# A change to a kernel

A Trainium2 kernel in raw Bass. Each change is traced through the code before it is run; then its result is given, and at the end why.

## The inputs

The reference program's inputs, by name, type and shape:

~~~text
x: float32 [4096, 256]
adj: float32 [4096, 4096]
L0_gnn_W: float32 [256, 256]
L0_gnn_b: float32 [256]
L1_gnn_weight: float32 [256, 256]
L2_gnn_weight: float32 [256, 256]
L2_gnn_bias: float32 [256]
~~~

## The kernel

This version passes the check below.

~~~python
import concourse.bass as bass
from concourse import mybir
from contextlib import ExitStack
P = 128
F32 = mybir.dt.float32
F16 = mybir.dt.float16
I32 = mybir.dt.int32
ALU = mybir.AluOpType
ACT = mybir.ActivationFunctionType
AX = mybir.AxisListType
RMAX = bass.bass_isa.ReduceOp.max
LN_EPS = 1e-5
ATTN_EPS = 1e-8
NORM_EPS = 1e-8
HEAD_EPS = 1e-12
ASC = 2.0 ** 14
VSC = 16.0
EXPONENT_BITS = 0x7F800000
SEMS = """w_loaded b_loaded bias_loaded wmax_part wmax_all p2_clamped p2_masked p2_inv thr_step scaled_w
ident_zero ident_f ident_16 ones_set half_set
deg_zero part_sum at_ready0 acc_done0 y_saved row_saved deg_added
cnt_ready cnt_step deg_step f0_ready cnt1_ready dinv_ready s1_ready r3_clamped r3_ready f3_a f3_b f3_c f3_ready
relu1 epi_done1 acc_done1 x_biased
sumsq_ready ss_clamped inv_ready hn_ready tn_done hnhi_ready hnt_ready s_done exp_done p_done phi_done p_ready
pv_done rden_ready rsc_ready epi_done2 acc_done3 epi_done3 out_stored x1_ready""".split()
PREP_SEMS = "bn_done aggr_done var_ready rstd_ready xn_ready tp_done ht_ready o_done s_ready hi_ready val_ready".split()
def since(eng, sem, count):
    if isinstance(count, int) and count <= 0:
        return
    eng.wait_ge(sem, count)
def steps(eng, n, unroll, lag, body):
    head = -(-(lag + 2) // unroll) * unroll
    for k in range(head):
        body(k, k % unroll, lambda d, k=k: 0 <= k - d < n)
    if n > head:
        with eng.Fori(head, n - unroll + 1, unroll) as k0:
            for u in range(unroll):
                body(k0 + u, u, lambda d: True)
    for k in range(max(n, head), n + lag):
        body(k, k % unroll, lambda d, k=k: 0 <= k - d < n)
def gnn_kernel(nc, x, adj, w0, b0, w1, w2, bias2, out):
    N, D = x.shape
    NB = N // P
    C = D // P
    GB = 4
    NG = NB // GB
    TQ = 8
    NQ = NB // TQ
    assert D == 256 and N % 512 == 0
    x_v = x.rearrange("(t p) d -> p t d", p=P)
    adj_v = adj.rearrange("(t p) j -> t p j", p=P)
    out_v = out.rearrange("(t p) d -> t p d", p=P)
    at_dram = nc.dram_tensor("at_dram", (NB, P, N), F16, kind="Internal").ap()
    with ExitStack() as ctx:
        def sb(name, shape, dt):
            return ctx.enter_context(nc.sbuf_tensor(name, shape, dt))
        sem = {n: ctx.enter_context(nc.semaphore(n)) for n in SEMS}
        prep = [{n: ctx.enter_context(nc.semaphore(f"{n}_{l}")) for n in PREP_SEMS} for l in range(4)]
        x_loaded = [ctx.enter_context(nc.semaphore(f"x_loaded{i}")) for i in range(4)]
        adj_loaded = [ctx.enter_context(nc.semaphore(f"adj_loaded{i}")) for i in range(2)]
        tq_done = ctx.enter_context(nc.semaphore("tq_done"))
        at_stored = [ctx.enter_context(nc.semaphore(f"at_stored{i}")) for i in range(2)]
        a1_loaded = [ctx.enter_context(nc.semaphore(f"a1_loaded{i}")) for i in range(4)]
        a2_loaded = [ctx.enter_context(nc.semaphore(f"a2_loaded{i}")) for i in range(2)]
        a3_loaded = [ctx.enter_context(nc.semaphore(f"a3_loaded{i}")) for i in range(4)]
        xs = sb("xs", [P, NB, D], F32)
        HW = D + 2
        val_hi = [sb(f"val_hi{i}", [P, NB, HW], F16) for i in range(2)]
        val_lo = [sb(f"val_lo{i}", [P, NB, D], F16) for i in range(2)]
        hnt = sb("hnt", [P, 2, C, N], F16)
        y0 = hnt[:, :, :, :].rearrange("p a c n -> p (a c n)").bitcast(F32).rearrange("p (t d) -> p t d", d=D)
        ring = sb("ring", [P, 8 * N], F16)
        stage = [ring[:, i * 2 * N:(i + 1) * 2 * N].bitcast(F32) for i in range(2)]
        at16 = [ring[:, (4 + i) * N:(5 + i) * N] for i in range(2)]
        b0_bc = ring[:, 6 * N:6 * N + 2 * D].bitcast(F32)
        slot1 = [ring[:, i * N:(i + 1) * N] for i in range(4)]
        slot3 = [ring[:, (4 + i) * N:(5 + i) * N] for i in range(4)]
        group = [ring[:, 4 * N:8 * N].rearrange("p (b j i) -> p b j i", b=GB, i=P),
                 ring[:, 0:4 * N].rearrange("p (b j i) -> p b j i", b=GB, i=P)]
        w_all = sb("w_all", [P, 3 * C * D], F32)
        w = w_all[:, :].rearrange("p (l c d) -> p l c d", l=3, c=C)
        e_t = [w_all[:, i * 512:(i + 1) * 512] for i in range(2)]
        p_t = w_all[:, 1024:1536]
        xns = sb("xns", [P, 2 * D], F32)
        xn = [xns[:, i * D:(i + 1) * D] for i in range(2)]
        hs = sb("hs", [P, 4 * D], F32)
        ht = [hs[:, i * D:(i + 1) * D] for i in range(2)]
        s32 = [hs[:, (2 + i) * D:(3 + i) * D] for i in range(2)]
        p_hi = [hs[:, i * 256:(i + 1) * 256].bitcast(F16) for i in range(2)]
        p_lo = [hs[:, (2 + i) * 256:(3 + i) * 256].bitcast(F16) for i in range(2)]
        bias_bc = sb("bias_bc", [P, D], F32)
        ident_f = sb("ident_f", [P, P], F32)
        ident_16 = sb("ident_16", [P, P], F16)
        small = sb("small", [P, 320], F32)
        taken = [0]
        def col(n):
            taken[0] += n
            return small[:, taken[0] - n:taken[0]]
        deg = col(NB)
        part = col(NB)
        row = col(NB)
        f0 = col(NB)
        dinv = col(NB)
        s1 = col(NB)
        f3 = col(NB)
        half = col(NB)
        bn = [col(6) for _ in range(2)]
        mv = [col(2) for _ in range(2)]
        ve = [col(1) for _ in range(2)]
        rstd = [col(1) for _ in range(2)]
        ss = [col(1) for _ in range(2)]
        ssm = [col(1) for _ in range(2)]
        inv = [col(1) for _ in range(2)]
        rden = col(GB)
        rsc = col(GB)
        wpart = col(4)
        wmax = col(4)
        p2 = col(3)
        p2i = col(3)
        thr = col(1)
        carrier = col(1)
        cnt = part
        tmp = deg
        assert taken[0] <= 320
        ps = ctx.enter_context(nc.psum_tensor("ps", [P, 8, 512], F32))
        block = ctx.enter_context(nc.Block())
        @block.sync
        def _(sp):
            for l, wl in enumerate((w0, w1, w2)):
                sp.dma_start(w[:, l, :, :], wl.rearrange("(c p) d -> p c d", p=P)).then_inc(sem["w_loaded"], 16)
            sp.dma_start(b0_bc, b0.partition_broadcast(P)).then_inc(sem["b_loaded"], 16)
            for i in range(4):
                q = NB // 4
                sp.dma_start(xs[:, i * q:(i + 1) * q, :], x_v[:, i * q:(i + 1) * q, :]).then_inc(x_loaded[i], 16)
            sp.dma_start(bias_bc[:, :], bias2.partition_broadcast(P)).then_inc(sem["bias_loaded"], 16)
            def load_and_store(k, u, live):
                if live(0):
                    since(sp, tq_done, (k - 1) * NQ)
                    sp.dma_start(stage[u], adj_v[k, :, :]).then_inc(adj_loaded[u], 16)
                if live(2):
                    sp.wait_ge(sem["at_ready0"], (k - 1) * NQ)
                    sp.dma_start(at_dram[k - 2, :, :], at16[u]).then_inc(at_stored[u], 16)
            steps(sp, NB, 2, 2, load_and_store)
            for i in range(2):
                sp.wait_ge(at_stored[i], NB // 2 * 16)
            sp.wait_ge(sem["acc_done0"], NB)
            sp.wait_ge(sem["deg_added"], NB)
            def load1(k, u, live):
                since(sp, sem["acc_done1"], k - 3)
                sp.dma_start(slot1[u], at_dram[k, :, :]).then_inc(a1_loaded[u], 16)
                if isinstance(k, int) and k == 3:
                    sp.dma_start(group[0], at_dram[0:GB, :, :].rearrange("b p (j i) -> p b j i", i=P)).then_inc(a2_loaded[0], 16)
            steps(sp, NB, 4, 0, load1)
            sp.wait_ge(sem["acc_done1"], NB)
            sp.dma_start(group[1], at_dram[GB:2 * GB, :, :].rearrange("b p (j i) -> p b j i", i=P)).then_inc(a2_loaded[1], 16)
            with sp.Fori(2, NG - 1, 2) as g0:
                for u in range(2):
                    sp.wait_ge(sem["p_done"], (g0 + u - 1) * NB)
                    src = at_dram.rearrange("(g b) p (j i) -> g p b j i", b=GB, i=P)[g0 + u, :, :, :, :]
                    sp.dma_start(group[u], src).then_inc(a2_loaded[u], 16)
            sp.wait_ge(sem["p_done"], (NG - 1) * NB)
            def load3(k, u, live):
                since(sp, sem["acc_done3"], k - 3)
                sp.dma_start(slot3[u], at_dram[k, :, :]).then_inc(a3_loaded[u], 16)
            steps(sp, NB, 4, 0, load3)
        @block.gpsimd
        def _(pool):
            pool.memset(ident_f[:, :], 0.0).then_inc(sem["ident_zero"], 1)
            pool.memset(ident_16[:, :], 0.0).then_inc(sem["ident_zero"], 1)
            pool.memset(half, -0.5).then_inc(sem["half_set"], 1)
            for i in range(2):
                pool.memset(val_hi[i][:, :, D:D + 1], 1.0).then_inc(sem["ones_set"], 1)
            pool.wait_ge(sem["ident_zero"], 2)
            pool.affine_select(out=ident_f[:, :], in_=ident_f[:, :], compare_op=ALU.not_equal, fill=1.0,
                               base=0, pattern=[[-1, P]], channel_multiplier=1).then_inc(sem["ident_f"], 1)
            pool.affine_select(out=ident_16[:, :], in_=ident_16[:, :], compare_op=ALU.not_equal, fill=ASC,
                               base=0, pattern=[[-1, P]], channel_multiplier=1).then_inc(sem["ident_16"], 1)
            pool.wait_ge(sem["wmax_part"], 4)
            pool.partition_all_reduce(wmax, wpart, P, RMAX).then_inc(sem["wmax_all"], 1)
            pool.wait_ge(sem["half_set"], 1)
            def rstds(l):
                def body(k, u, live):
                    pool.wait_ge(prep[l]["var_ready"], k + 1)
                    nc.gpsimd.tensor_tensor(rstd[u], ve[u], half[:, 0:1], ALU.pow).then_inc(prep[l]["rstd_ready"], 1)
                return body
            steps(pool, NB, 2, 0, rstds(0))
            pool.wait_ge(sem["cnt1_ready"], 1)
            nc.gpsimd.tensor_tensor(dinv, dinv, half, ALU.pow).then_inc(sem["dinv_ready"], 1)
            pool.wait_ge(sem["r3_clamped"], 1)
            nc.gpsimd.tensor_tensor(f3, f3, half, ALU.pow).then_inc(sem["r3_ready"], 1)
            steps(pool, NB, 2, 0, rstds(1))
            def powers2(k, u, live):
                rstds(2)(k, u, live)
                pool.wait_ge(sem["ss_clamped"], k + 1)
                nc.gpsimd.tensor_tensor(inv[u], ssm[u], half[:, 0:1], ALU.pow).then_inc(sem["inv_ready"], 1)
            steps(pool, NB, 2, 0, powers2)
            steps(pool, NB, 2, 0, rstds(3))
        def carry_wait():
            nc.vector.memset(carrier, 0.0)
        def stats(dve, l, k, u, scale=1.0):
            s = prep[l]
            carry_wait()
            nc.vector.bn_stats(bn[u], xs[:, k, :]).then_inc(s["bn_done"], 1)
            dve.wait_ge(s["bn_done"], k + 1)
            carry_wait()
            nc.vector.bn_aggr(mv[u], bn[u]).then_inc(s["aggr_done"], 1)
            dve.wait_ge(s["aggr_done"], k + 1)
            nc.vector.tensor_scalar(ve[u], mv[u][:, 1:2], scale, LN_EPS * scale, ALU.mult, ALU.add).then_inc(s["var_ready"], 1)
        def normalize(dve, l, k, u):
            s = prep[l]
            dve.wait_ge(s["rstd_ready"], k + 1)
            if l < 3:
                since(dve, s["tp_done"], k - 1)
            nc.vector.tensor_scalar(xn[u], xs[:, k, :], mv[u][:, 0:1], rstd[u],
                                    ALU.subtract, ALU.mult).then_inc(s["xn_ready"], 1)
        def low_part(dve, l, k, u):
            s = prep[l]
            dve.wait_ge(s["hi_ready"], k + 1)
            nc.vector.tensor_tensor(val_lo[l % 2][:, k, :], s32[u], val_hi[l % 2][:, k, 0:D],
                                    ALU.subtract).then_inc(s["val_ready"], 1)
        @block.vector
        def _(dve):
            nc.vector.memset(deg, 0.0).then_inc(sem["deg_zero"], 1)
            dve.wait_ge(sem["w_loaded"], 48)
            for l in range(3):
                nc.vector.tensor_reduce(wpart[:, l:l + 1], w[:, l, :, :], AX.XY, ALU.max,
                                        apply_absolute_value=True).then_inc(sem["wmax_part"], 1)
            dve.wait_ge(sem["b_loaded"], 16)
            nc.vector.tensor_reduce(wpart[:, 3:4], b0_bc, AX.X, ALU.max,
                                    apply_absolute_value=True).then_inc(sem["wmax_part"], 1)
            dve.wait_ge(sem["wmax_all"], 1)
            nc.vector.tensor_tensor(wmax[:, 0:1], wmax[:, 0:1], wmax[:, 3:4], ALU.max).then_inc(sem["p2_clamped"], 1)
            dve.wait_ge(sem["p2_clamped"], 1)
            nc.vector.tensor_scalar(p2, wmax[:, 0:3], 2.0 ** -60, None, ALU.max).then_inc(sem["p2_clamped"], 1)
            dve.wait_ge(sem["p2_clamped"], 2)
            nc.vector.tensor_scalar(p2.bitcast(I32), p2.bitcast(I32), EXPONENT_BITS, None,
                                    ALU.bitwise_and).then_inc(sem["p2_masked"], 1)
            dve.wait_ge(sem["p2_masked"], 1)
            nc.vector.reciprocal(p2i, p2).then_inc(sem["p2_inv"], 1)
            dve.wait_ge(sem["p2_inv"], 1)
            nc.vector.tensor_scalar(thr, p2i[:, 2:3], NORM_EPS * VSC, None, ALU.mult).then_inc(sem["thr_step"], 1)
            dve.wait_ge(sem["thr_step"], 1)
            nc.vector.tensor_tensor(thr, thr, thr, ALU.mult).then_inc(sem["thr_step"], 1)
            for l in range(3):
                nc.vector.tensor_scalar(w[:, l, :, :], w[:, l, :, :], p2i[:, l:l + 1], VSC,
                                        ALU.mult, ALU.mult).then_inc(sem["scaled_w"], 1)
            nc.vector.tensor_scalar(b0_bc, b0_bc, p2i[:, 0:1], VSC, ALU.mult, ALU.mult).then_inc(sem["scaled_w"], 1)
            dve.wait_ge(sem["scaled_w"], 4)
            for i in range(4):
                dve.wait_ge(x_loaded[i], 16)
            def prep0(k, u, live):
                if live(0):
                    stats(dve, 0, k, u)
                if live(1):
                    normalize(dve, 0, k - 1, 1 - u)
                if live(2):
                    dve.wait_ge(prep[0]["o_done"], k - 1)
                    since(dve, prep[0]["hi_ready"], k - 3)
                    nc.vector.tensor_tensor(s32[u], ps[:, 6 + u, 0:D], b0_bc, ALU.add).then_inc(prep[0]["s_ready"], 1)
                    low_part(dve, 0, k - 2, u)
            steps(dve, NB, 2, 2, prep0)
            dve.wait_ge(sem["deg_zero"], 1)
            def sums0(k, u, live):
                if live(0):
                    since(dve, sem["deg_added"], k)
                    dve.wait_ge(sem["at_ready0"], (k + 1) * NQ)
                    nc.vector.tensor_reduce(part, at16[u].rearrange("p (j i) -> p j i", i=P),
                                            AX.X, ALU.add).then_inc(sem["part_sum"], 1)
                    dve.wait_ge(sem["part_sum"], k + 1)
                    nc.vector.tensor_tensor(deg, deg, part, ALU.add).then_inc(sem["deg_added"], 1)
                if live(1):
                    dve.wait_ge(sem["acc_done0"], k)
                    nc.vector.tensor_copy(y0[:, k - 1, :], ps[:, 5 - u, 0:D])
                    nc.vector.tensor_copy(row[:, bass.ds(k - 1, 1)], ps[:, 5 - u, D:D + 1]).then_inc(sem["y_saved"], 1)
            steps(dve, NB, 2, 1, sums0)
            dve.wait_ge(sem["deg_added"], NB)
            nc.vector.reciprocal(f0, deg).then_inc(sem["f0_ready"], 1)
            dve.wait_ge(sem["y_saved"], NB)
            nc.vector.tensor_scalar(dinv, row, 1.0 / ASC, 1.0, ALU.mult, ALU.add).then_inc(sem["cnt1_ready"], 1)
            nc.vector.tensor_scalar(cnt, row, 1.0 / ASC, None, ALU.mult).then_inc(sem["cnt_ready"], 1)
            dve.wait_ge(sem["cnt_ready"], 1)
            nc.vector.tensor_scalar(f3, cnt, HEAD_EPS ** 2, None, ALU.max).then_inc(sem["r3_clamped"], 1)
            dve.wait_ge(sem["f0_ready"], 1)
            nc.vector.tensor_scalar(f0, f0, p2[:, 0:1], 1.0 / VSC, ALU.mult, ALU.mult).then_inc(sem["f0_ready"], 1)
            dve.wait_ge(sem["dinv_ready"], 1)
            nc.vector.tensor_scalar(s1, dinv, p2[:, 1:2], 1.0 / (ASC * VSC), ALU.mult, ALU.mult).then_inc(sem["s1_ready"], 1)
            dve.wait_ge(sem["r3_ready"], 1)
            nc.vector.tensor_scalar(f3, f3, 1.0, None, ALU.add).then_inc(sem["f3_a"], 1)
            dve.wait_ge(sem["f3_a"], 1)
            nc.vector.tensor_tensor(tmp, cnt, f3, ALU.mult).then_inc(sem["f3_b"], 1)
            dve.wait_ge(sem["f3_b"], 1)
            nc.vector.reciprocal(tmp, tmp).then_inc(sem["f3_c"], 1)
            dve.wait_ge(sem["f3_c"], 1)
            nc.vector.scalar_tensor_tensor(f3, f3, 1.0 / (ASC * VSC), tmp, ALU.mult, ALU.mult).then_inc(sem["f3_ready"], 1)
            dve.wait_ge(sem["f0_ready"], 2)
            dve.wait_ge(sem["s1_ready"], 1)
            dve.wait_ge(sem["f3_ready"], 1)
            def prep1(k, u, live):
                if live(0):
                    nc.vector.scalar_tensor_tensor(xs[:, k, :], y0[:, k, :], f0[:, bass.ds(k, 1)], xs[:, k, :],
                                                   ALU.mult, ALU.add).then_inc(sem["x1_ready"], 1)
                    dve.wait_ge(sem["x1_ready"], k + 1)
                    stats(dve, 1, k, u)
                if live(1):
                    normalize(dve, 1, k - 1, 1 - u)
                if live(2):
                    dve.wait_ge(prep[1]["s_ready"], k - 1)
                    nc.vector.tensor_copy(val_hi[1][:, k - 2, 0:D], s32[u]).then_inc(prep[1]["hi_ready"], 1)
                    low_part(dve, 1, k - 2, u)
            steps(dve, NB, 2, 2, prep1)
            def layer1(k, u, live):
                if live(0):
                    dve.wait_ge(sem["acc_done1"], k + 1)
                    since(dve, sem["hn_ready"], k - 1)
                    nc.vector.tensor_scalar(xn[u], ps[:, u, 0:D], s1[:, bass.ds(k, 1)], 0.0,
                                            ALU.mult, ALU.max).then_inc(sem["relu1"], 1)
                    dve.wait_ge(sem["relu1"], k + 1)
                    nc.vector.tensor_tensor(xs[:, k, :], xs[:, k, :], xn[u], ALU.add).then_inc(sem["epi_done1"], 1)
                    dve.wait_ge(sem["epi_done1"], k + 1)
                    stats(dve, 2, k, u)
                    normalize(dve, 2, k, u)
                    dve.wait_ge(prep[2]["xn_ready"], k + 1)
                    nc.vector.tensor_tensor(xs[:, k, :], xs[:, k, :], bias_bc[:, :], ALU.add).then_inc(sem["x_biased"], 1)
                    dve.wait_ge(prep[2]["s_ready"], k + 1)
                    nc.vector.tensor_copy(val_hi[0][:, k, 0:D], s32[u]).then_inc(prep[2]["hi_ready"], 1)
                    dve.wait_ge(sem["sumsq_ready"], k + 1)
                    nc.vector.tensor_tensor(ssm[u], ss[u], thr, ALU.max).then_inc(sem["ss_clamped"], 1)
                    low_part(dve, 2, k, u)
                    dve.wait_ge(sem["inv_ready"], k + 1)
                    dve.wait_ge(prep[2]["val_ready"], k + 1)
                    nc.vector.tensor_scalar(s32[u], s32[u], inv[u], VSC, ALU.mult, ALU.mult).then_inc(sem["hn_ready"], 1)
                    dve.wait_ge(sem["hnhi_ready"], k + 1)
                    nc.vector.tensor_tensor(hnt[:, 1, :, bass.ds(k * P, P)], ps[:, 5, 0:D].rearrange("p (c i) -> p c i", c=C),
                                            hnt[:, 0, :, bass.ds(k * P, P)], ALU.subtract).then_inc(sem["hnt_ready"], 1)
            dve.wait_ge(sem["bias_loaded"], 16)
            dve.wait_ge(sem["thr_step"], 2)
            steps(dve, NB, 2, 0, layer1)
            def results2(g):
                dve.wait_ge(sem["pv_done"], (g + 1) * NB)
                for b in range(GB):
                    nc.vector.reciprocal(rden[:, b:b + 1], ps[:, b, D:D + 1]).then_inc(sem["rden_ready"], 1)
                dve.wait_ge(sem["rden_ready"], (g + 1) * GB)
                nc.vector.tensor_scalar(rsc, rden, p2[:, 2:3], 1.0 / VSC, ALU.mult, ALU.mult).then_inc(sem["rsc_ready"], 1)
                dve.wait_ge(sem["rsc_ready"], g + 1)
                for b in range(GB):
                    nc.vector.scalar_tensor_tensor(xs[:, g * GB + b, :], ps[:, b, 0:D], rsc[:, b:b + 1],
                                                   xs[:, g * GB + b, :], ALU.mult, ALU.add).then_inc(sem["epi_done2"], 1)
            def prep3(g, b):
                k, u, s = g * GB + b, b % 2, prep[3]
                dve.wait_ge(sem["epi_done2"], k + 2)
                stats(dve, 3, k, u, 1.0 / VSC ** 2)
                normalize(dve, 3, k, u)
                dve.wait_ge(s["xn_ready"], k + 1)
                nc.vector.tensor_scalar(val_hi[1][:, k, 0:D], xn[u], 0.0, None, ALU.max).then_inc(s["hi_ready"], 1)
                dve.wait_ge(s["hi_ready"], k + 1)
                nc.vector.scalar_tensor_tensor(val_lo[1][:, k, :], xn[u], 0.0, val_hi[1][:, k, 0:D],
                                               ALU.max, ALU.subtract).then_inc(s["val_ready"], 1)
            def attention(g, gu, first):
                dve.wait_ge(a2_loaded[gu], g * 8 + 16 - 8 * gu)
                for j in range(NB):
                    n, u = g * NB + j, j % 2
                    since(dve, sem["p_ready"], n)
                    dve.wait_ge(sem["exp_done"], n + 1)
                    nc.vector.scalar_tensor_tensor(p_t.rearrange("p (b i) -> p b i", i=P), group[gu][:, :, j, :],
                                                   ATTN_EPS * ASC, e_t[u].rearrange("p (b i) -> p b i", i=P),
                                                   ALU.add, ALU.mult).then_inc(sem["p_done"], 1)
                    if j >= 2:
                        dve.wait_ge(sem["pv_done"], n - 1)
                    dve.wait_ge(sem["p_done"], n + 1)
                    nc.vector.tensor_copy(p_hi[u], p_t).then_inc(sem["phi_done"], 1)
                    dve.wait_ge(sem["phi_done"], n + 1)
                    nc.vector.tensor_tensor(p_lo[u], p_t, p_hi[u], ALU.subtract).then_inc(sem["p_ready"], 1)
                    if j % 8 == 7 and not first:
                        prep3(g - 1, j // 8)
                results2(g)
            dve.sem_inc(sem["epi_done2"], 1)
            attention(0, 0, True)
            attention(1, 1, False)
            with dve.Fori(2, NG - 1, 2) as g0:
                for gu in range(2):
                    attention(g0 + gu, gu, False)
            for b in range(GB):
                prep3(NG - 1, b)
            def layer3(k, u, live):
                dve.wait_ge(sem["acc_done3"], k + 1)
                nc.vector.scalar_tensor_tensor(xs[:, k, :], ps[:, 4 + u, 0:D], f3[:, bass.ds(k, 1)], xs[:, k, :],
                                               ALU.mult, ALU.add).then_inc(sem["epi_done3"], 1)
            steps(dve, NB, 2, 0, layer3)
        @block.scalar
        def _(act):
            def relu(l, k, u, bank, lag):
                s = prep[l]
                act.wait_ge(s["tp_done"], k + 1)
                since(act, s["o_done"], k - 1)
                nc.scalar.activation(ht[u], ps[:, bank, 0:D], ACT.Relu).then_inc(s["ht_ready"], 1)
            def prep0(k, u, live):
                if live(0):
                    relu(0, k, u, 4 + u, 2)
                if live(1):
                    act.wait_ge(prep[0]["s_ready"], k)
                    nc.scalar.activation(val_hi[0][:, k - 1, 0:D], s32[1 - u], ACT.Copy).then_inc(prep[0]["hi_ready"], 1)
            steps(act, NB, 2, 1, prep0)
            def tiles0(k, u, live):
                for q in range(NQ):
                    act.wait_ge(tq_done, k * NQ + q + 1)
                    if q == 0:
                        since(act, sem["acc_done0"], k - 1)
                        since(act, sem["part_sum"], k - 1)
                        if not (isinstance(k, int) and k < 2):
                            act.wait_ge(at_stored[u], k * 8 - 8 * u)
                    nc.scalar.activation(at16[u][:, q * TQ * P:(q + 1) * TQ * P],
                                         ps[:, 2 * (q % 2):2 * (q % 2) + 2, :], ACT.Copy,
                                         scale=ASC).then_inc(sem["at_ready0"], 1)
            steps(act, NB, 2, 0, tiles0)
            def prep1(k, u, live):
                if live(0):
                    relu(1, k, u, 4 + u, 2)
                if live(1):
                    if isinstance(k, int) and k == 1:
                        act.wait_ge(sem["dinv_ready"], 1)
                    act.wait_ge(prep[1]["o_done"], k)
                    since(act, prep[1]["val_ready"], k - 2)
                    nc.scalar.activation(s32[1 - u], ps[:, 7 - u, 0:D], ACT.Copy,
                                         scale=dinv[:, bass.ds(k - 1, 1)]).then_inc(prep[1]["s_ready"], 1)
            steps(act, NB, 2, 1, prep1)
            def layer1(k, u, live):
                relu(2, k, u, 4, 1)
                act.wait_ge(prep[2]["o_done"], k + 1)
                since(act, sem["tn_done"], k - 1)
                nc.scalar.activation(s32[u], ps[:, 6, 0:D], ACT.Copy).then_inc(prep[2]["s_ready"], 1)
                act.wait_ge(prep[2]["s_ready"], k + 1)
                nc.scalar.activation(ps[:, 6, 0:D], ps[:, 6, 0:D], ACT.Square, accum_out=ss[u]).then_inc(sem["sumsq_ready"], 1)
                act.wait_ge(sem["tn_done"], k + 1)
                nc.scalar.activation(hnt[:, 0, :, bass.ds(k * P, P)], ps[:, 5, 0:D].rearrange("p (c i) -> p c i", c=C),
                                     ACT.Copy).then_inc(sem["hnhi_ready"], 1)
            steps(act, NB, 2, 0, layer1)
            def exps(k, u, live):
                act.wait_ge(sem["s_done"], k + 1)
                since(act, sem["p_done"], k - 1)
                nc.scalar.activation(e_t[u % 2], ps[:, 4 + u, :], ACT.Exp, scale=1.0 / VSC ** 2).then_inc(sem["exp_done"], 1)
            steps(act, NG * NB, 4, 0, exps)
            def store(k, u, live):
                act.wait_ge(sem["epi_done3"], k + 1)
                act.dma_start(out_v[k, :, :], xs[:, k, :]).then_inc(sem["out_stored"], 16)
            steps(act, NB, 2, 0, store)
            act.wait_ge(sem["out_stored"], NB * 16)
        @block.tensor
        def _(pe):
            def transposes(l, k, u, bank, lag):
                s = prep[l]
                pe.wait_ge(s["xn_ready"], k + 1)
                since(pe, s["ht_ready"], k - lag + 1)
                for c in range(C):
                    last = nc.tensor.transpose(ps[:, bank, c * P:(c + 1) * P], xn[u][:, c * P:(c + 1) * P], ident_f[:, :])
                last.then_inc(s["tp_done"], 1)
            def project(l, k, u, bank, free, freed):
                s = prep[l]
                pe.wait_ge(s["ht_ready"], k + 1)
                since(pe, free, freed)
                for c in range(C):
                    last = nc.tensor.matmul(ps[:, bank, 0:D], ht[u][:, c * P:(c + 1) * P], w[:, l, c, :],
                                            start=(c == 0), stop=(c == C - 1))
                last.then_inc(s["o_done"], 1)
            def prepare(l):
                def body(k, u, live):
                    if live(0):
                        transposes(l, k, u, 4 + u, 2)
                    if live(1):
                        project(l, k - 1, 1 - u, 7 - u, prep[l]["s_ready"], k - 2)
                return body
            def block_sum(bank, at, v, j, start, stop):
                nc.tensor.matmul(ps[:, bank, 0:D + 1], at, val_hi[v][:, j, 0:D + 1], start=start, stop=False)
                return nc.tensor.matmul(ps[:, bank, 0:D], at, val_lo[v][:, j, :], start=False, stop=stop)
            pe.wait_ge(sem["ident_f"], 1)
            pe.wait_ge(sem["scaled_w"], 4)
            steps(pe, NB, 2, 1, prepare(0))
            pe.wait_ge(prep[0]["val_ready"], NB)
            pe.wait_ge(sem["ones_set"], 2)
            def layer0(k, u, live):
                for q in range(NQ):
                    if live(0):
                        if q == 0:
                            pe.wait_ge(adj_loaded[u], k * 8 + 16 - 8 * u)
                        since(pe, sem["at_ready0"], k * NQ + q - 1)
                        for r in range(TQ):
                            j = q * TQ + r
                            last = nc.tensor.transpose(ps[:, 2 * (q % 2) + r // 4, (r % 4) * P:(r % 4 + 1) * P],
                                                       stage[u][:, j * P:(j + 1) * P], ident_f[:, :])
                        last.then_inc(tq_done, 1)
                    if live(1):
                        pe.wait_ge(sem["at_ready0"], (k - 1) * NQ + q + 1)
                        if q == 0:
                            since(pe, sem["y_saved"], k - 2)
                        for r in range(TQ):
                            j = q * TQ + r
                            last = block_sum(5 - u, at16[1 - u][:, j * P:(j + 1) * P], 0, j, j == 0, j == NB - 1)
                        if q == NQ - 1:
                            last.then_inc(sem["acc_done0"], 1)
            steps(pe, NB, 2, 1, layer0)
            steps(pe, NB, 2, 1, prepare(1))
            pe.wait_ge(prep[1]["val_ready"], NB)
            pe.wait_ge(sem["ident_16"], 1)
            def transpose_unit(k, u):
                pe.wait_ge(sem["hn_ready"], k + 1)
                since(pe, sem["hnt_ready"], k)
                for c in range(C):
                    last = nc.tensor.transpose(ps[:, 5, c * P:(c + 1) * P], s32[u][:, c * P:(c + 1) * P], ident_f[:, :])
                last.then_inc(sem["tn_done"], 1)
            def layer1(k, u4, live):
                u = u4 % 2
                if live(0):
                    pe.wait_ge(a1_loaded[u4], k * 4 + 16 - 4 * u4)
                    since(pe, sem["epi_done1"], k - 1)
                for j in range(NB):
                    if live(0):
                        block_sum(u, slot1[u4][:, j * P:(j + 1) * P], 1, j, j == 0, False)
                    if live(1):
                        if j == 14:
                            transposes(2, k - 1, 1 - u, 4, 1)
                        if j == 20:
                            project(2, k - 1, 1 - u, 6, sem["sumsq_ready"], k - 1)
                        if j == 30:
                            transpose_unit(k - 1, 1 - u)
                if live(0):
                    block_sum(u, ident_16[:, :], 1, k, False, True).then_inc(sem["acc_done1"], 1)
            steps(pe, NB, 4, 1, layer1)
            pe.wait_ge(sem["hnt_ready"], NB)
            pe.wait_ge(prep[2]["val_ready"], NB)
            def scores(g, j):
                n, bank = g * NB + j, 4 + j % 4
                if j >= 4:
                    pe.wait_ge(sem["exp_done"], n - 3)
                passes = [(0, 0), (0, 1), (1, 0)]
                for c in range(C):
                    for a, b in passes:
                        last = nc.tensor.matmul(ps[:, bank, :], hnt[:, a, c, j * P:(j + 1) * P],
                                                hnt[:, b, c, bass.ds(g * GB * P, GB * P)],
                                                start=(c == 0 and (a, b) == (0, 0)),
                                                stop=(c == C - 1 and (a, b) == (1, 0)))
                last.then_inc(sem["s_done"], 1)
            def weighted(g, j):
                n, u = g * NB + j, j % 2
                pe.wait_ge(sem["p_ready"], n + 1)
                if j == 0:
                    pe.wait_ge(sem["epi_done2"], g * GB + 1)
                for b in range(GB):
                    block_sum(b, p_hi[u][:, b * P:(b + 1) * P], 0, j, j == 0, False)
                    last = nc.tensor.matmul(ps[:, b, 0:D + 1], p_lo[u][:, b * P:(b + 1) * P], val_hi[0][:, j, 0:D + 1],
                                            start=False, stop=(j == NB - 1))
                last.then_inc(sem["pv_done"], 1)
            with pe.Fori(0, NG, 1) as g:
                scores(g, 0)
                scores(g, 1)
                for j in range(NB):
                    if j + 2 < NB:
                        scores(g, j + 2)
                    weighted(g, j)
            pe.wait_ge(prep[3]["val_ready"], NB)
            def layer3(k, u4, live):
                u = u4 % 2
                pe.wait_ge(a3_loaded[u4], k * 4 + 16 - 4 * u4)
                since(pe, sem["epi_done3"], k - 1)
                for j in range(NB):
                    last = block_sum(4 + u, slot3[u4][:, j * P:(j + 1) * P], 1, j, j == 0, j == NB - 1)
                last.then_inc(sem["acc_done3"], 1)
            steps(pe, NB, 4, 0, layer3)
_INS = ['x', 'adj', 'L0_gnn_W', 'L0_gnn_b', 'L1_gnn_weight', 'L2_gnn_weight', 'L2_gnn_bias']
def kernel(**inputs):
    import numpy as _np
    import concourse.bacc as _bacc
    from concourse import mybir as _mybir
    from concourse.bass_utils import run_bass_kernel_spmd as _run
    nc = _bacc.Bacc("TRN2", target_bir_lowering=False, num_devices=1)
    arrays, args = {}, []
    for name in _INS:
        a = _np.ascontiguousarray(inputs[name])
        arrays[f"in_{name}"] = a
        args.append(nc.dram_tensor(f"in_{name}", a.shape, _mybir.dt.from_np(a.dtype), kind="ExternalInput").ap())
    out = nc.dram_tensor("out", inputs["x"].shape, _mybir.dt.float32, kind="ExternalOutput").ap()
    gnn_kernel(nc, *args, out)
    r = _run(nc, [arrays], core_ids=[0])
    return r.results[0]["out"]
~~~

## The check

Each version is built for the chip and then run in the instruction-level simulator with its race detector on. The run must end, and the outputs must be finite and agree with the reference within bounds. A version can fail by a data race, a semaphore race, a deadlock, NaN or inf, wrong values, a read of memory that it has not written, or a refusal by the build. The simulator fills memory that was never written with NaN and refuses most reads of bytes that still belong to an earlier tile.

## Change 1, to the kernel above

~~~diff
--- before.py
+++ after.py
@@ -17,7 +17,7 @@
 VSC = 16.0
 EXPONENT_BITS = 0x7F800000
 SEMS = """w_loaded b_loaded bias_loaded wmax_part wmax_all p2_clamped p2_masked p2_inv thr_step scaled_w
-ident_zero ident_f ident_16 ones_set half_set
+ident_zero ident_f ident_16 one_16 cast_done ones_set half_set
 deg_zero part_sum at_ready0 acc_done0 y_saved row_saved deg_added
 cnt_ready cnt_step deg_step f0_ready cnt1_ready dinv_ready s1_ready r3_clamped r3_ready f3_a f3_b f3_c f3_ready
 relu1 epi_done1 acc_done1 x_biased
@@ -72,6 +72,7 @@
         ring = sb("ring", [P, 8 * N], F16)
         stage = [ring[:, i * 2 * N:(i + 1) * 2 * N].bitcast(F32) for i in range(2)]
         at16 = [ring[:, (4 + i) * N:(5 + i) * N] for i in range(2)]
+        cast16 = [ring[:, (6 + i) * N:(7 + i) * N] for i in range(2)]
         b0_bc = ring[:, 6 * N:6 * N + 2 * D].bitcast(F32)
         slot1 = [ring[:, i * N:(i + 1) * N] for i in range(4)]
         slot3 = [ring[:, (4 + i) * N:(5 + i) * N] for i in range(4)]
@@ -80,17 +81,18 @@
         w_all = sb("w_all", [P, 3 * C * D], F32)
         w = w_all[:, :].rearrange("p (l c d) -> p l c d", l=3, c=C)
         e_t = [w_all[:, i * 512:(i + 1) * 512] for i in range(2)]
-        p_t = w_all[:, 1024:1536]
-        xns = sb("xns", [P, 2 * D], F32)
-        xn = [xns[:, i * D:(i + 1) * D] for i in range(2)]
+        misc = sb("misc", [P, 3 * D], F32)
+        xn = [misc[:, i * D:(i + 1) * D] for i in range(2)]
+        bias_bc = misc[:, 2 * D:3 * D]
+        p_t = [w_all[:, 1024:1536], misc[:, D:3 * D]]
         hs = sb("hs", [P, 4 * D], F32)
         ht = [hs[:, i * D:(i + 1) * D] for i in range(2)]
         s32 = [hs[:, (2 + i) * D:(3 + i) * D] for i in range(2)]
         p_hi = [hs[:, i * 256:(i + 1) * 256].bitcast(F16) for i in range(2)]
         p_lo = [hs[:, (2 + i) * 256:(3 + i) * 256].bitcast(F16) for i in range(2)]
-        bias_bc = sb("bias_bc", [P, D], F32)
         ident_f = sb("ident_f", [P, P], F32)
         ident_16 = sb("ident_16", [P, P], F16)
+        one_16 = sb("one_16", [P, P], F16)
         small = sb("small", [P, 320], F32)
         taken = [0]
         def col(n):
@@ -132,10 +134,10 @@
             for i in range(4):
                 q = NB // 4
                 sp.dma_start(xs[:, i * q:(i + 1) * q, :], x_v[:, i * q:(i + 1) * q, :]).then_inc(x_loaded[i], 16)
-            sp.dma_start(bias_bc[:, :], bias2.partition_broadcast(P)).then_inc(sem["bias_loaded"], 16)
+            sp.dma_start(bias_bc, bias2.partition_broadcast(P)).then_inc(sem["bias_loaded"], 16)
             def load_and_store(k, u, live):
                 if live(0):
-                    since(sp, tq_done, (k - 1) * NQ)
+                    since(sp, sem["cast_done"], k - 1)
                     sp.dma_start(stage[u], adj_v[k, :, :]).then_inc(adj_loaded[u], 16)
                 if live(2):
                     sp.wait_ge(sem["at_ready0"], (k - 1) * NQ)
@@ -170,11 +172,14 @@
             pool.memset(half, -0.5).then_inc(sem["half_set"], 1)
             for i in range(2):
                 pool.memset(val_hi[i][:, :, D:D + 1], 1.0).then_inc(sem["ones_set"], 1)
-            pool.wait_ge(sem["ident_zero"], 2)
+            pool.memset(one_16[:, :], 0.0).then_inc(sem["ident_zero"], 1)
+            pool.wait_ge(sem["ident_zero"], 3)
             pool.affine_select(out=ident_f[:, :], in_=ident_f[:, :], compare_op=ALU.not_equal, fill=1.0,
                                base=0, pattern=[[-1, P]], channel_multiplier=1).then_inc(sem["ident_f"], 1)
             pool.affine_select(out=ident_16[:, :], in_=ident_16[:, :], compare_op=ALU.not_equal, fill=ASC,
                                base=0, pattern=[[-1, P]], channel_multiplier=1).then_inc(sem["ident_16"], 1)
+            pool.affine_select(out=one_16[:, :], in_=one_16[:, :], compare_op=ALU.not_equal, fill=1.0,
+                               base=0, pattern=[[-1, P]], channel_multiplier=1).then_inc(sem["one_16"], 1)
             pool.wait_ge(sem["wmax_part"], 4)
             pool.partition_all_reduce(wmax, wpart, P, RMAX).then_inc(sem["wmax_all"], 1)
             pool.wait_ge(sem["half_set"], 1)
@@ -262,17 +267,21 @@
             dve.wait_ge(sem["deg_zero"], 1)
             def sums0(k, u, live):
                 if live(0):
-                    since(dve, sem["deg_added"], k)
-                    dve.wait_ge(sem["at_ready0"], (k + 1) * NQ)
-                    nc.vector.tensor_reduce(part, at16[u].rearrange("p (j i) -> p j i", i=P),
+                    dve.wait_ge(adj_loaded[u], k * 8 + 16 - 8 * u)
+                    since(dve, tq_done, (k - 1) * NQ)
+                    nc.vector.tensor_copy(cast16[u], stage[u]).then_inc(sem["cast_done"], 1)
+                if live(1):
+                    since(dve, sem["deg_added"], k - 1)
+                    dve.wait_ge(sem["at_ready0"], k * NQ)
+                    nc.vector.tensor_reduce(part, at16[1 - u].rearrange("p (j i) -> p j i", i=P),
                                             AX.X, ALU.add).then_inc(sem["part_sum"], 1)
-                    dve.wait_ge(sem["part_sum"], k + 1)
+                    dve.wait_ge(sem["part_sum"], k)
                     nc.vector.tensor_tensor(deg, deg, part, ALU.add).then_inc(sem["deg_added"], 1)
-                if live(1):
-                    dve.wait_ge(sem["acc_done0"], k)
-                    nc.vector.tensor_copy(y0[:, k - 1, :], ps[:, 5 - u, 0:D])
-                    nc.vector.tensor_copy(row[:, bass.ds(k - 1, 1)], ps[:, 5 - u, D:D + 1]).then_inc(sem["y_saved"], 1)
-            steps(dve, NB, 2, 1, sums0)
+                if live(2):
+                    dve.wait_ge(sem["acc_done0"], k - 1)
+                    nc.vector.tensor_copy(y0[:, k - 2, :], ps[:, 4 + u, 0:D])
+                    nc.vector.tensor_copy(row[:, bass.ds(k - 2, 1)], ps[:, 4 + u, D:D + 1]).then_inc(sem["y_saved"], 1)
+            steps(dve, NB, 2, 2, sums0)
             dve.wait_ge(sem["deg_added"], NB)
             nc.vector.reciprocal(f0, deg).then_inc(sem["f0_ready"], 1)
             dve.wait_ge(sem["y_saved"], NB)
@@ -320,7 +329,7 @@
                     stats(dve, 2, k, u)
                     normalize(dve, 2, k, u)
                     dve.wait_ge(prep[2]["xn_ready"], k + 1)
-                    nc.vector.tensor_tensor(xs[:, k, :], xs[:, k, :], bias_bc[:, :], ALU.add).then_inc(sem["x_biased"], 1)
+                    nc.vector.tensor_tensor(xs[:, k, :], xs[:, k, :], bias_bc, ALU.add).then_inc(sem["x_biased"], 1)
                     dve.wait_ge(prep[2]["s_ready"], k + 1)
                     nc.vector.tensor_copy(val_hi[0][:, k, 0:D], s32[u]).then_inc(prep[2]["hi_ready"], 1)
                     dve.wait_ge(sem["sumsq_ready"], k + 1)
@@ -346,8 +355,9 @@
                     nc.vector.scalar_tensor_tensor(xs[:, g * GB + b, :], ps[:, b, 0:D], rsc[:, b:b + 1],
                                                    xs[:, g * GB + b, :], ALU.mult, ALU.add).then_inc(sem["epi_done2"], 1)
             def prep3(g, b):
-                k, u, s = g * GB + b, b % 2, prep[3]
+                k, u, s = g * GB + b, 0, prep[3]
                 dve.wait_ge(sem["epi_done2"], k + 2)
+                since(dve, s["val_ready"], k)
                 stats(dve, 3, k, u, 1.0 / VSC ** 2)
                 normalize(dve, 3, k, u)
                 dve.wait_ge(s["xn_ready"], k + 1)
@@ -357,19 +367,19 @@
                                                ALU.max, ALU.subtract).then_inc(s["val_ready"], 1)
             def attention(g, gu, first):
                 dve.wait_ge(a2_loaded[gu], g * 8 + 16 - 8 * gu)
-                for j in range(NB):
+                for j in range(NB + 1):
                     n, u = g * NB + j, j % 2
-                    since(dve, sem["p_ready"], n)
-                    dve.wait_ge(sem["exp_done"], n + 1)
-                    nc.vector.scalar_tensor_tensor(p_t.rearrange("p (b i) -> p b i", i=P), group[gu][:, :, j, :],
-                                                   ATTN_EPS * ASC, e_t[u].rearrange("p (b i) -> p b i", i=P),
-                                                   ALU.add, ALU.mult).then_inc(sem["p_done"], 1)
-                    if j >= 2:
-                        dve.wait_ge(sem["pv_done"], n - 1)
-                    dve.wait_ge(sem["p_done"], n + 1)
-                    nc.vector.tensor_copy(p_hi[u], p_t).then_inc(sem["phi_done"], 1)
-                    dve.wait_ge(sem["phi_done"], n + 1)
-                    nc.vector.tensor_tensor(p_lo[u], p_t, p_hi[u], ALU.subtract).then_inc(sem["p_ready"], 1)
+                    if j < NB:
+                        since(dve, sem["p_ready"], n - 1)
+                        dve.wait_ge(sem["exp_done"], n + 1)
+                        nc.vector.scalar_tensor_tensor(p_t[u].rearrange("p (b i) -> p b i", i=P), group[gu][:, :, j, :],
+                                                       ATTN_EPS * ASC, e_t[u].rearrange("p (b i) -> p b i", i=P),
+                                                       ALU.add, ALU.mult).then_inc(sem["p_done"], 1)
+                    if j >= 1:
+                        if j >= 3:
+                            dve.wait_ge(sem["pv_done"], n - 2)
+                        dve.wait_ge(sem["phi_done"], n)
+                        nc.vector.tensor_tensor(p_lo[1 - u], p_t[1 - u], p_hi[1 - u], ALU.subtract).then_inc(sem["p_ready"], 1)
                     if j % 8 == 7 and not first:
                         prep3(g - 1, j // 8)
                 results2(g)
@@ -409,7 +419,7 @@
                         if not (isinstance(k, int) and k < 2):
                             act.wait_ge(at_stored[u], k * 8 - 8 * u)
                     nc.scalar.activation(at16[u][:, q * TQ * P:(q + 1) * TQ * P],
-                                         ps[:, 2 * (q % 2):2 * (q % 2) + 2, :], ACT.Copy,
+                                         ps[:, q % 4, :].bitcast(F16), ACT.Copy,
                                          scale=ASC).then_inc(sem["at_ready0"], 1)
             steps(act, NB, 2, 0, tiles0)
             def prep1(k, u, live):
@@ -435,10 +445,15 @@
                                      ACT.Copy).then_inc(sem["hnhi_ready"], 1)
             steps(act, NB, 2, 0, layer1)
             def exps(k, u, live):
-                act.wait_ge(sem["s_done"], k + 1)
-                since(act, sem["p_done"], k - 1)
-                nc.scalar.activation(e_t[u % 2], ps[:, 4 + u, :], ACT.Exp, scale=1.0 / VSC ** 2).then_inc(sem["exp_done"], 1)
-            steps(act, NG * NB, 4, 0, exps)
+                if live(0):
+                    act.wait_ge(sem["s_done"], k + 1)
+                    since(act, sem["p_done"], k - 1)
+                    nc.scalar.activation(e_t[u % 2], ps[:, 4 + u, :], ACT.Exp, scale=1.0 / VSC ** 2).then_inc(sem["exp_done"], 1)
+                if live(1):
+                    act.wait_ge(sem["p_done"], k)
+                    since(act, sem["pv_done"], k - 2)
+                    nc.scalar.activation(p_hi[(u + 1) % 2], p_t[(u + 1) % 2], ACT.Copy).then_inc(sem["phi_done"], 1)
+            steps(act, NG * NB, 4, 1, exps)
             def store(k, u, live):
                 act.wait_ge(sem["epi_done3"], k + 1)
                 act.dma_start(out_v[k, :, :], xs[:, k, :]).then_inc(sem["out_stored"], 16)
@@ -476,16 +491,17 @@
             steps(pe, NB, 2, 1, prepare(0))
             pe.wait_ge(prep[0]["val_ready"], NB)
             pe.wait_ge(sem["ones_set"], 2)
+            pe.wait_ge(sem["one_16"], 1)
             def layer0(k, u, live):
                 for q in range(NQ):
                     if live(0):
                         if q == 0:
-                            pe.wait_ge(adj_loaded[u], k * 8 + 16 - 8 * u)
-                        since(pe, sem["at_ready0"], k * NQ + q - 1)
+                            pe.wait_ge(sem["cast_done"], k + 1)
+                        since(pe, sem["at_ready0"], k * NQ + q - 3)
                         for r in range(TQ):
                             j = q * TQ + r
-                            last = nc.tensor.transpose(ps[:, 2 * (q % 2) + r // 4, (r % 4) * P:(r % 4 + 1) * P],
-                                                       stage[u][:, j * P:(j + 1) * P], ident_f[:, :])
+                            last = nc.tensor.transpose(ps[:, q % 4, :].bitcast(F16)[:, r * P:(r + 1) * P],
+                                                       cast16[u][:, j * P:(j + 1) * P], one_16[:, :])
                         last.then_inc(tq_done, 1)
                     if live(1):
                         pe.wait_ge(sem["at_ready0"], (k - 1) * NQ + q + 1)
~~~

### Trace

1. The hunks, in order.
 - SEMS gains `one_16` and `cast_done`.
 - `cast16` is placed in `ring` columns 6N..8N, over `b0_bc`.
 - `misc` replaces `xns` and `bias_bc`. `p_t` becomes a pair, with `p_t[1]` over `xn[1]` and `bias_bc`. `one_16` is a new tensor.
 - SP: the stage reload waits on `cast_done`.
 - Pool: `one_16` is zeroed and made an identity.
 - DVE `sums0`: a cast is added, and the sums and the y copies each move back one trip.
 - `prep3`: `u` is fixed at 0, with a new `val_ready` wait.
 - `attention`: runs NB+1 trips. The `p_hi` copy leaves DVE and `p_lo` trails by one trip.
 - ACT `tiles0`: reads one bank as F16.
 - ACT `exps`: gains a lag of 1 and the `p_hi` copy.
 - PE `layer0`: transposes `cast16` in F16 into bank `q % 4`.

2. Sizes. `if j == 30` needs NB above 30, and NB is a multiple of 8 through NQ. At NB = 32 (N = 4096), bytes per partition are: xs 32768, val_hi 33024, val_lo 32768, hnt 32768, ring 65536, w_all 6144, misc 3072, hs 4096, ident_f 512, ident_16 256, one_16 256, small 1280. The sum is 212480. The Trainium skill gives about 208 KiB usable, or about 212,800, so only a few hundred bytes remain. NB = 40 would not fit. So NB = 32, NQ = 4, NG = 8.

3. `cast16` against `b0_bc`: does a cast overwrite the bias while it is still read? The last reader is the `prep0` add with `s_ready`. ACT waits on that, and DVE then waits on `hi_ready` in `low_part` before any cast. Closed.

4. Stage and cast reuse.
 - SP load k waits `cast_done >= k-1`. For k = 2 that is 1, cast 0, the reader of `stage[0]`.
 - Cast k waits `tq_done >= (k-1)*NQ`. For k = 2 that is 4, all transposes of tile 0.
 - The `adj_loaded` target `k*8+16-8*u` gives 16, 16, 32, 32.
 - PE waits `cast_done >= k+1`.
 All four agree.

5. Transpose legality. Input, identity and output are all F16. Each output is 128 contiguous elements starting at a multiple of 256 bytes, so every pair is an aligned word, as the Trainium skill's PSUM page requires for 2-byte transposes. Eight of them fill 2048 bytes, one bank. `one_16` is zeroed before `ident_zero >= 3`, filled, and waited on by PE.

6. Bank reuse: unit k*4+q uses bank q, and its predecessor k*4+q-4 is evacuated when `at_ready0` reaches k*4+q-3, which is the wait. ACT reads a bank only after its `tq_done`. Banks 4 and 5 hold the accumulators, apart from 0 to 3.

7. `sums0`. Trip k casts k, reduces k-1 from `at16[1 - u]` at `at_ready0 >= 4k`, and copies y of k-2 from bank 4+u. PE wrote tile k-2 in trip k-1 to bank 5-(k-1)%2, which equals 4+k%2. PE reuses the bank in its trip k+1, after `y_saved >= k-1`. Trips n and n+1 drain the rest.
 A cycle here? ACT tile k needs `part_sum >= k-1`, made in DVE trip k-1, and `acc_done0 >= k-1`, made in PE trip k-1. Every edge points to an earlier trip, so none closes.

8. `misc` aliasing. `p_t[1]` is first written at attention j = 1, after `exp_done`. That follows `s_done`, and PE issued scores after the layer 2 transposes that read `xn[1]`. The last `bias_bc` read precedes the `val_ready` that DVE itself waits on in `layer1`. Ordered.

9. `prep3` with `u = 0`: who fills `rstd[0]`? Pool still runs `steps(pool, NB, 2, 0, rstds(3))`, whose body uses u = k % 2. At k = 1 DVE writes `ve[0]`; Pool reads `ve[1]`, left by layer 2, and writes `rstd[1]`. DVE then normalizes with `rstd[0]`, the factor of block 0. Odd blocks therefore get the previous block's factor: finite but wrong values, for as far as the run gets. No unordered access results, since `var_ready` and `rstd_ready` still order the engines.

10. Attention inside one group: slots. ACT trip k writes `p_hi[(k-1)%2]` after `p_done >= k` and `pv_done >= k-2`, which frees index k-3. DVE writes `p_t[n%2]` after `p_ready >= n-1`, covering the `p_lo` reader n-2, and that reader followed `phi_done`, so the ACT read is also over. `p_lo` of n-1 waits `pv_done >= n-2`. The slots are sound.

11. Attention inside one group: progress. At n = 5, `p_ready` 6 needs `p_lo` of 5. DVE does it in trip 6, after p of 6, which needs exp 6 and so scores 6. PE issues scores(j+2) before weighted(j), so scores 6 and 7 are ahead of weighted 5. Mid-group the chain moves.

12. The group boundary, g = 0: what lets `weighted(0, 31)` start?
 - PE waits `p_ready >= 32`. The guard `if j + 2 < NB` means no scores of group 1 have been issued; `scores(1, 0)` comes after this wait on PE's own stream.
 - The 32nd `p_ready` comes from DVE trip j = 32: n = 32, `dve.wait_ge(sem["phi_done"], n)`, hence `phi_done >= 32`.
 - The 32nd `phi_done` is the ACT copy of index 31, in `exps` trip k = 32 under `live(1)`.
 - That trip begins with `live(0)`, true since 32 < 256, and `act.wait_ge(sem["s_done"], k + 1)`, hence `s_done >= 33`.
 - The 33rd `s_done` comes from `scores(1, 0)`, behind PE's wait for `p_ready` 32.
 The cycle is PE `p_ready` 32, DVE `phi_done` 32, ACT `s_done` 33, back to PE.

13. Could another increment break it? `s_done` is raised only in `scores`, once per call, giving 32 from group 0. `phi_done` is raised only in `exps`, and `p_ready` only after `p_lo`. Each wait stands at the head of its engine's stream, so no later instruction passes it. The old DVE copy of `p_hi` did not depend on the next exp; the moved one does.

14. Ranking. The wait cycle of step 12 is met on every schedule at the end of the first attention group. The stale `rstd` of step 9 arises only from `prep3`, called with `not first` from group 1 on, so the run never reaches it. Nothing earlier in layers 0 and 1 was found to race or to be refused. The forecast is a hang, with PE, DVE and ACT stopped at `p_ready` 32, `phi_done` 32 and `s_done` 33.

Verdict before the run: it deadlocks (chance of passing: 2 in 100).

### Result

The version deadlocked.

~~~text
DeadlockException: Deadlock detected!
simulate(): machine quiescent with 41 timeline(s) still parked — deadlock:
  core 0 I-1213: parked on SemWait { wait: SyncWait { sync_type: semaphore, id: 151, ant_name: Some("phi_done"), wait_mode: sem_ge_imm, wait_value: Some(32), wait_reg: None }, receive_overhead_ns: 7 }
  core 0 I-2739: parked on SemWait { wait: SyncWait { sync_type: semaphore, id: 148, ant_name: Some("s_done"), wait_mode: sem_ge_reg, wait_value: None, wait_reg: Some("Activation_tmp_2735") }, receive_overhead_ns: 4 }
  core 0 I-336: parked on SemWait { wait: SyncWait { sync_type: semaphore, id: 196, ant_name: Some("var_ready_3"), wait_mode: sem_ge_imm, wait_value: Some(1), wait_reg: None }, receive_overhead_ns: 35 }
[cut]
~~~

## Trying a fix

Step 12: DVE's phi_done 32 at I-1213 and ACT's register-valued s_done wait close its cycle; likely value 33. Pool's var_ready_3 at 1 is starved behind it. Copying before ACT's next exp breaks it on every trip; step 9's slot mismatch is mended in Pool.

~~~diff
--- before.py
+++ after.py
@@ -200,5 +200,5 @@
                 nc.gpsimd.tensor_tensor(inv[u], ssm[u], half[:, 0:1], ALU.pow).then_inc(sem["inv_ready"], 1)
             steps(pool, NB, 2, 0, powers2)
-            steps(pool, NB, 2, 0, rstds(3))
+            steps(pool, NB, 2, 0, lambda k, u, live: rstds(3)(k, 0, live))
         def carry_wait():
             nc.vector.memset(carrier, 0.0)
@@ -446,12 +446,12 @@
             steps(act, NB, 2, 0, layer1)
             def exps(k, u, live):
-                if live(0):
-                    act.wait_ge(sem["s_done"], k + 1)
-                    since(act, sem["p_done"], k - 1)
-                    nc.scalar.activation(e_t[u % 2], ps[:, 4 + u, :], ACT.Exp, scale=1.0 / VSC ** 2).then_inc(sem["exp_done"], 1)
                 if live(1):
                     act.wait_ge(sem["p_done"], k)
                     since(act, sem["pv_done"], k - 2)
                     nc.scalar.activation(p_hi[(u + 1) % 2], p_t[(u + 1) % 2], ACT.Copy).then_inc(sem["phi_done"], 1)
+                if live(0):
+                    act.wait_ge(sem["s_done"], k + 1)
+                    since(act, sem["p_done"], k - 1)
+                    nc.scalar.activation(e_t[u % 2], ps[:, 4 + u, :], ACT.Exp, scale=1.0 / VSC ** 2).then_inc(sem["exp_done"], 1)
             steps(act, NG * NB, 4, 1, exps)
             def store(k, u, live):
~~~

The copy of index 31 now needs only p_done 32 and pv_done 30, both from group 0, so phi_done 32 and p_ready 32 arrive before scores(1, 0). Pool and prep3 share slot 0; DVE waits rstd_ready, xn_ready and val_ready before its reuse. No space or increment is added. Remaining risks are a race first reached after the hang and the F16 adjacency cast; both look small. Chance of passing: 87 in 100.

The patched version passed the check.

The run confirms that the patched order ends and stays within bounds; it was not run on a chip. The swap cures the cycle but orders more than needed: inside a group, exp k now also waits for `p_done` k, so the one-trip lead is given up. By the code, swapping only on each group's first trip would do; that was not run. The Pool slot hunk was not tested alone. The printed lines give neither the `s_done` value nor PE's wait for `p_ready` 32; both are read from the code. DVE at `phi_done` 32 has passed `exp_done` 32 and lacks the copy of index 31, so ACT's `s_done` wait is that of trip 32, for 33.

## Why change 1 failed

The rule comes from the code: each wait holds back all that follows it on its engine, so a group's last result may not stand behind a wait for the next group's first score when, as here, PE issues that score only after this group's last result. Before the change DVE copied `p_hi` itself, needing from ACT only `exp_done` n + 1, so group 0 closed without a score of group 1. The Trainium skill says engines meet only through semaphores, so a chip would hang too (not run).

The trace in hindsight. The forecast was right, and step 12 decided it. Step 7's "Every edge points to an earlier trip" is too wide: PE trip k waits for DVE's cast of the same trip (`cast_done` k + 1), and ACT waits for PE's `tq_done` of the same tile. Such same-trip waits run only one way, from SP to DVE to PE to ACT, so still no cycle closes there. Step 9's second fault is real in the code, and the patched version mends it by giving Pool's layer 3 trips slot 0. The run shows that this slot choice passes with the swap; it does not show whether the stale `rstd[0]` alone would have left the check's bounds.

To carry over. When work is moved behind a lagging trip of another engine's loop, check at the group boundary whether that trip's leading wait needs an item of the next group that the consumer issues only after this group's last result.
